# Three graph-convolution layers with layer norm, residuals and an edge-attention aggregation

A Trainium2 kernel in raw Bass, and a series of changes to it. Each change is traced through the code, then its result is given.

Each layer walks `NT` node tiles through `drive`, with `U = 3` rotating slots for most of its SBUF buffers and for `psA` and `psB`. The sync engine loads and stores tiles, Pool gathers neighbour rows by indirect DMA, PE transposes and multiplies in `psA` and `psB`, and ACT and DVE copy, normalise and add between them. Most hand-overs are semaphores of the `Layer` class whose awaited counts grow with the tile number; a few, such as `ln2_aggr` and `sc_made`, stand outside it. Where the flag read by `is_general` is set, a fallback loop first goes over `EC` chunks of 128 edges, gathering running maxima and sums from `maxden` and `sums_tab[k]`, updating them on DVE and scattering them back. In that loop `g.got`, `g.dve` and `g.put` tie the gathers, the 17 counted DVE steps and the scatters together.

## The inputs

The reference program's inputs, by name, type and shape:

~~~text
x: float32 [50000, 256]
src: int32 [50000]
dst: int32 [50000]
edge_attr_64: float32 [50000, 64]
L0_gnn_W1l: float32 [256, 256]
L0_gnn_b1: float32 [256]
L0_gnn_W1r: float32 [256, 256]
L0_gnn_W2l: float32 [256, 256]
L0_gnn_b2: float32 [256]
L0_gnn_W2r: float32 [256, 256]
L1_gnn_W: float32 [256, 256]
L1_gnn_A: float32 [1, 576]
~~~

## The kernel

This version passes the check below. Parts that the changes do not touch are left out, as marked.

~~~python
from contextlib import ExitStack
import numpy as np
import concourse.bass as bass
from concourse import mybir
F32 = mybir.dt.float32
BF16 = mybir.dt.bfloat16
I32 = mybir.dt.int32
ALU = mybir.AluOpType
ACT = mybir.ActivationFunctionType
AX_X = mybir.AxisListType.X
P = 128
U = 3
LN_G = 5
WIN = 256
CH = 64
KCH = WIN // CH
SLOTS = WIN // P
TG = 100
GR = 4
PAD_DST = 52000
SKIP = 1.0e6
BIG = 1.0e30
EPS = 1e-5
ALPHA = 0.2
LQ = 17
class Step:
    def __init__(self, i, j, n, u):
        self.i, self.j, self.n, self.u = i, j, n, u
        self.t = i * u + j
    def at(self, d):
        return Step(self.i + (self.j + d) // self.u, (self.j + d) % self.u, self.n, self.u)
    @property
    def real(self):
        return not isinstance(self.t, int) or 0 <= self.t < self.n
    @property
    def reuse(self):
        return not isinstance(self.t, int) or self.t >= self.u
def drive(eng, n, u, body, lead=1, flush=2):
    m = (n - 1 - u) // u
    for t in range(-lead, u):
        body(Step(t // u, t % u, n, u))
    with eng.Fori(1, m) as i:
        for j in range(u):
            body(Step(i, j, n, u))
    for t in range(u * m, n + flush):
        body(Step(t // u, t % u, n, u))
def uses(n, u, j):
    return (n - j + u - 1) // u
def gnn_program(nc, x, src, dst, edge_attr, W1l, b1, W1r, W2l, b2, W2r, W, A, out):
    N, D = x.shape
    E = src.shape[0]
    ED = edge_attr.shape[1]
    H = D // P
    NT = (N + P - 1) // P
    TAIL = N - (NT - 1) * P
    NP = NT * P
    EC = (E + P - 1) // P
    ETAIL = E - (EC - 1) * P
    EB = 4
    SR = TG * GR * 2
    LB = (NT - 1) // LN_G
# ... lines 62 to 64 left out
    with ctx:
        def sb(name, shape, dt=F32):
            return ctx.enter_context(nc.sbuf_tensor(name, shape, dt))
        def sem(name):
            return ctx.enter_context(nc.semaphore(name))
        def dram(name, shape, dt=F32):
            return nc.dram_tensor(name, shape, dt, kind="Internal")
# ... lines 72 to 92 left out
        PADS = SR * CH - E
# ... lines 94 to 96 left out
        w_nat = sb("w_nat", [P, 5, H, D])
        w_T = sb("w_T", [P, 5, H, D])
        bias_full = sb("bias_full", [P, 2, D])
        bias_rest = sb("bias_rest", [P, 2, D])
# ... lines 101 to 104 left out
        a_edge = sb("a_edge", [P, ED])
        v_rows = sb("v_rows", [P, 2, D])
        src_rows = sb("src_rows", [P, EB, P], I32)
        dst_rows = sb("dst_rows", [P, EB, P], I32)
# ... lines 109 to 139 left out
        ln_x = sb("ln_x", [P, U, LN_G, D])
        ln_h = sb("ln_h", [P, U, LN_G, D])
        ln_st = sb("ln_st", [P, U, LN_G, 6])
        ln_mv = sb("ln_mv", [P, U, LN_G, 2])
        ln_sd = sb("ln_sd", [P, U, LN_G])
        ln_rs = sb("ln_rs", [P, U, LN_G])
        ln_nm = sb("ln_nm", [P, U, LN_G])
        idx_t = sb("idx_t", [P, U, SLOTS], I32)
        own = sb("own", [P, U, D])
        res = sb("res", [P, U, D])
        rows = sb("rows", [P, U, SLOTS, D])
        sel = sb("sel", [P, U, SLOTS, P])
        oper = sb("oper", [P, U, 2 * D])
        h_out = sb("h_out", [P, U, D])
        x_out = sb("x_out", [P, U, D])
        t_st = sb("t_st", [P, U, 6])
        t_mv = sb("t_mv", [P, U, 2])
        t_sd = sb("t_sd", [P, U])
        t_rs = sb("t_rs", [P, U])
        t_nm = sb("t_nm", [P, U])
        prod = sb("prod", [P, 2, D])
        t_sc = sb("t_sc", [P, U, 2])
        score_c = sb("score_c", [P, 2, EB * P])
        score_r = edge_f
        idx_l = sb("idx_l", [P, 2, 2, LQ], I32)
        got_l = sb("got_l", [P, 2, 2, LQ])
        ea = sb("ea", [P, 2, LQ, ED])
        ea_p = sb("ea_p", [P, LQ, ED])
        ea_r = sb("ea_r", [P, LQ])
        g_idx = sb("g_idx", [P, 2], I32)
        g_msg = sb("g_msg", [P, D])
        g_acc = sb("g_acc", [P, D])
        g_md = sb("g_md", [P, 2])
# ... lines 173 to 188 left out
        psA = [ctx.enter_context(nc.psum_tensor(f"psA{j}", [P, 512], F32)) for j in range(U)]
        psB = [ctx.enter_context(nc.psum_tensor(f"psB{j}", [P, 512], F32)) for j in range(U)]
        psX = ctx.enter_context(nc.psum_tensor("psX", [P, 512], F32))
        psY = ctx.enter_context(nc.psum_tensor("psY", [P, 512], F32))
        banks = [psA[0], psA[1], psA[2], psB[0], psB[1]]
        s_const = sem("s_const")
        s_w = sem("s_w")
# ... lines 196 to 206 left out
        s_flag = sem("s_flag")
        s_turn = sem("s_turn")
        s_pl = sem("s_pl")
        ln_ld = [sem(f"ln_ld{j}") for j in range(U)]
# ... lines 211 to 218 left out
        def link(eng, ins, s=s_dv, count=dve_n):
            count[0] += 1
            ins.then_inc(s, 1)
            eng.wait_ge(s, count[0])
        class Layer:
            def __init__(self, k):
                self.k = k
                self.idx = sem(f"idx_copied{k}")
                self.own_ld = [sem(f"own_ld{k}_{j}") for j in range(U)]
                self.res_ld = [sem(f"res_ld{k}_{j}") for j in range(U)]
                self.rows_ld = [sem(f"rows_ld{k}_{j}") for j in range(U)]
                self.h_st = [sem(f"h_st{k}_{j}") for j in range(U)]
                self.x_st = [sem(f"x_st{k}_{j}") for j in range(U)]
                self.sel = sem(f"sel_made{k}")
                self.transposed = sem(f"own_transposed{k}")
                self.aggregated = sem(f"aggregated{k}")
                self.oper = sem(f"operands_copied{k}")
                self.dense = sem(f"dense{k}")
                self.h = sem(f"h_made{k}")
                self.x = sem(f"x_made{k}")
                self.ready = sem(f"windows_ready{k}")
        L = [Layer(k) for k in range(3)]
        ln2_stats = sem("ln2_stats")
        ln2_aggr = sem("ln2_aggr")
        ln2_std = sem("ln2_std")
        ln2_rcp = sem("ln2_rcp")
        ln2_scale = sem("ln2_scale")
        sc_prod = sem("sc_prod")
        sc_made = sem("sc_made")
# ... lines 248 to 260 left out
        def table_written(eng, k):
            if k == 0:
                for j in range(U):
                    eng.wait_ge(ln_stored[j], 16 * uses(LB + 1, U, j) + 16 * (j == 0))
            else:
                for j in range(U):
                    eng.wait_ge(L[k - 1].h_st[j], 16 * uses(NT, U, j))
        class General:
            def __init__(self, k):
                self.init = sem(f"g_init{k}")
                self.iv = sem(f"g_iv{k}")
                self.pool = sem(f"g_pool{k}")
                self.got = sem(f"g_got{k}")
                self.put = sem(f"g_put{k}")
                self.dve = sem(f"g_dve{k}")
                self.pe = sem(f"g_pe{k}")
                self.act = sem(f"g_act{k}")
                self.den = sem(f"g_den{k}")
                self.fin = sem(f"g_fin{k}")
        GEN = [General(k) for k in range(3)]
        GDV = 17
        def general_sync(sp, k):
            g = GEN[k]
            sp.wait_ge(g.iv, 1)
            sp.dma_start(sums_tab[k][:, :].rearrange("(t p) d -> p t d", p=P),
                         zeros[:, :].unsqueeze(1).to_broadcast([P, NT, D])).then_inc(g.init, 16)
            sp.dma_start(maxden[:, :].rearrange("(t p) d -> p t d", p=P),
                         g_init[:, :].unsqueeze(1).to_broadcast([P, NT, 2]),
                         allow_slow_non_contiguous=True).then_inc(g.init, 16)
            sp.wait_ge(g.put, 32 * EC)
            sp.dma_start(g_all[:, :, :], maxden[:, :].rearrange("(t p) d -> p t d", p=P),
                         allow_slow_non_contiguous=True).then_inc(g.den, 16)
        def general_pool(pool, k):
            g = GEN[k]
            pool.wait_ge(g.init, 32)
            last_row = pool.to_reg(NP - 1)
            with pool.Fori(0, EC) as c:
                nc.gpsimd.tensor_copy(g_idx[:, 0:1], src_c[:, bass.ds(c, 1)])
                nc.gpsimd.tensor_copy(g_idx[:, 1:2], dst_c[:, bass.ds(c, 1)]).then_inc(g.pool, 1)
                pool.wait_ge(g.pool, c + 1)
                pool.sem_inc(s_turn, 1)
                for buf, tab, n in ((g_msg, rows_tab[k], 0), (g_md, maxden, 1), (g_acc, sums_tab[k], 1)):
                    nc.gpsimd.indirect_dma_start(
                        out=buf[:, :], out_offset=None, in_=tab[:, :],
                        in_offset=bass.IndirectOffsetOnAxis(ap=g_idx[:, n:n + 1], axis=0),
                        bounds_check=last_row, oob_is_err=False).then_inc(g.got, 16)
                pool.wait_ge(g.dve, GDV * (c + 1))
                pool.sem_inc(s_turn, 1)
                for buf, tab in ((g_mdn, maxden), (g_new, sums_tab[k])):
                    nc.gpsimd.indirect_dma_start(
                        out=tab[:, :], out_offset=bass.IndirectOffsetOnAxis(ap=g_to[:, 0:1], axis=0),
                        in_=buf[:, :], in_offset=None,
                        bounds_check=last_row, oob_is_err=False).then_inc(g.put, 16)
                pool.wait_ge(g.put, 32 * (c + 1))
            pool.wait_ge(g.put, 32 * EC)
            nc.gpsimd.memset(idx_c[:, :, :], SKIP)
            nc.gpsimd.memset(loc_c[:, :, :], -1.0).then_inc(g.pool, 1)
            pool.wait_ge(g.pool, EC + 1)
            nc.gpsimd.iota(idx_c[:, 0, 0:NT], pattern=[[P, NT]], base=0,
                           channel_multiplier=1).then_inc(g.fin, 1)
        def general_tensor(pe, k):
            g = GEN[k]
            with pe.Fori(0, EC) as c:
                pe.wait_ge(g.dve, GDV * c + 2)
                nc.tensor.transpose(psX[:, 0:P], g_wide[:, 0, :], ident[:, :])
                nc.tensor.transpose(psX[:, P:2 * P], g_wide[:, 1, :], ident[:, :]).then_inc(g.pe, 1)
                pe.wait_ge(g.dve, GDV * c + 11)
                pe.wait_ge(g.got, 48 * (c + 1))
                nc.tensor.matmul(psY[:, 0:D], g_wt[:, :], g_msg[:, :], start=True, stop=True)
                nc.tensor.matmul(psY[:, D:D + 1], g_wt[:, :], ones[:, 0:1], start=True,
                                 stop=True).then_inc(g.pe, 1)
        def general_scalar(act, k):
            g = GEN[k]
            with act.Fori(0, EC) as c:
                act.wait_ge(g.dve, GDV * c + 10)
                nc.scalar.activation(g_ex[:, :], g_df[:, :], ACT.Exp).then_inc(g.act, 1)
        def general_vector(dve, k):
            g = GEN[k]
# ... lines 339 to 342 left out
            nc.vector.memset(g_md[:, :], 0.0)
            if k < 2:
                nc.vector.memset(logit_c[:, :], 0.0)
            nc.vector.drain().then_inc(g.iv, 1)
            dve.wait_ge(g.iv, 2)
            with dve.Fori(0, EC) as c:
                n = [0]
                def step(ins, wait=True):
                    n[0] += 1
                    ins.then_inc(g.dve, 1)
                    if wait:
                        dve.wait_ge(g.dve, GDV * c + n[0])
                step(nc.vector.tensor_scalar(g_wide[:, 0, :], dst_f[:, bass.ds(c, 1)].to_broadcast([P, P]), 0.0,
                                             None, ALU.add), False)
                step(nc.vector.tensor_copy(g_wide[:, 1, :], logit_c[:, bass.ds(c, 1)].to_broadcast([P, P])), False)
                step(nc.vector.tensor_copy(g_dst[:, 0:1], dst_f[:, bass.ds(c, 1)]), False)
                step(nc.vector.tensor_copy(g_dst[:, 1:2], logit_c[:, bass.ds(c, 1)]))
                dve.wait_ge(g.pe, 2 * c + 1)
                step(nc.vector.tensor_scalar(g_eq[:, :], psX[:, 0:P], g_dst[:, 0:1], None, ALU.is_equal))
                nc.vector.tensor_scalar(g_t1[:, :], g_eq[:, :], -1.0, BIG, ALU.add, ALU.mult)
                step(nc.vector.tensor_tensor(g_t2[:, :], g_eq[:, :], psX[:, P:2 * P], ALU.mult))
                step(nc.vector.tensor_tensor(g_t1[:, :], g_t1[:, :], g_t2[:, :], ALU.add))
                step(nc.vector.tensor_reduce(g_mx[:, :], g_t1[:, :], AX_X, ALU.max))
                dve.wait_ge(g.got, 48 * (c + 1))
                step(nc.vector.tensor_tensor(g_mdn[:, 0:1], g_mx[:, :], g_md[:, 0:1], ALU.max))
                nc.vector.tensor_tensor(g_df[:, 0:1], g_dst[:, 1:2], g_mdn[:, 0:1], ALU.subtract)
                step(nc.vector.tensor_tensor(g_df[:, 1:2], g_md[:, 0:1], g_mdn[:, 0:1], ALU.subtract))
                dve.wait_ge(g.act, c + 1)
                step(nc.vector.tensor_scalar(g_wt[:, :], g_eq[:, :], g_ex[:, 0:1], None, ALU.mult))
                step(nc.vector.tensor_tensor(g_t2[:, :], g_eq[:, :], lower[:, :], ALU.mult))
                step(nc.vector.tensor_reduce(g_rk[:, :], g_t2[:, :], AX_X, ALU.max))
                step(nc.vector.scalar_tensor_tensor(g_to_f[:, 0:1], g_rk[:, :], SKIP, g_dst[:, 0:1],
                                                    ALU.mult, ALU.add))
                step(nc.vector.tensor_copy(g_to[:, 0:1], g_to_f[:, 0:1]))
                dve.wait_ge(g.pe, 2 * c + 2)
                step(nc.vector.scalar_tensor_tensor(g_new[:, :], g_acc[:, :], g_ex[:, 1:2], psY[:, 0:D],
                                                    ALU.mult, ALU.add))
                step(nc.vector.scalar_tensor_tensor(g_mdn[:, 1:2], g_md[:, 1:2], g_ex[:, 1:2],
                                                    psY[:, D:D + 1], ALU.mult, ALU.add), False)
                assert n[0] == GDV
                dve.wait_ge(g.put, 32 * (c + 1))
            dve.wait_ge(g.den, 16)
            dve.wait_ge(g.fin, 1)
            nc.vector.tensor_scalar(g_all[:, :, 1], g_all[:, :, 1], 0.5, None, ALU.max).then_inc(g.fin, 1)
            dve.wait_ge(g.fin, 2)
            nc.vector.reciprocal(wgt_c[:, 0, 0:NT], g_all[:, :, 1])
            nc.vector.tensor_copy(loc_c[:, 0, 0:NT], part_n[:, 0:1].to_broadcast([P, NT])).then_inc(g.fin, 1)
            dve.wait_ge(g.fin, 3)
        def is_general(eng):
            eng.wait_ge(s_flag, 1)
            return eng.value_load(general_i[0:1, 0:1], min_val=0, max_val=1) != 0
        def layer_sync(sp, k):
            y = L[k]
            def load(T):
                if not T.real:
                    return
                if k < 2:
                    if T.reuse:
                        sp.wait_ge(y.transposed, T.t - U + 1)
                    sp.dma_start(own[:, T.j, :], rows_tab[k][bass.ds(T.t * P, P), :]).then_inc(y.own_ld[T.j], 16)
                if k > 0:
                    if T.reuse:
                        sp.wait_ge(y.x, T.t - U + 1)
                    last = isinstance(T.t, int) and T.t == NT - 1
                    n = TAIL if last and k == 1 else P
                    tab = x if k == 1 else x1_tab
                    sp.dma_start(res[0:n, T.j, :], tab[bass.ds(T.t * P, n), :]).then_inc(y.res_ld[T.j], 16)
            def store_h(T):
                sp.wait_ge(y.h, T.t + 1)
                sp.dma_start(rows_tab[k + 1][bass.ds(T.t * P, P), :], h_out[:, T.j, :]).then_inc(y.h_st[T.j], 16)
            def store_x(T):
                last = isinstance(T.t, int) and T.t == NT - 1
                n = TAIL if last and k == 2 else P
                tab = x1_tab if k == 1 else out
                sp.wait_ge(y.x, T.t + 1)
                sp.dma_start(tab[bass.ds(T.t * P, n), :], x_out[0:n, T.j, :]).then_inc(y.x_st[T.j], 16)
            def body(T):
                if T.real and k > 0:
                    store_x(T)
                load(T.at(U))
                if T.real and k == 0:
                    store_h(T)
                if k == 1 and T.at(-1).real:
                    store_h(T.at(-1))
            table_written(sp, k)
            if k == 2:
# ... lines 429 to 433 left out
        def layer_pool(pool, k, tab):
            y = L[k]
            last_row = pool.to_reg(NP - 1)
            def body(T):
                if not T.real:
                    return
                if T.reuse:
                    pool.wait_ge(y.aggregated, T.t - U + 1)
                    pool.sem_inc(s_turn, 1)
                nc.gpsimd.tensor_copy(idx_t[:, T.j, :], idx_c[:, :, bass.ds(T.t, 1)].rearrange("p s o -> p (s o)"))\
                    .then_inc(y.idx, 1)
                pool.wait_ge(y.idx, T.t + 1)
                pool.sem_inc(s_turn, 1)
                for s in range(SLOTS):
                    nc.gpsimd.indirect_dma_start(
                        out=rows[:, T.j, s, :], out_offset=None, in_=tab[:, :],
                        in_offset=bass.IndirectOffsetOnAxis(ap=idx_t[:, T.j, s:s + 1], axis=0),
                        bounds_check=last_row, oob_is_err=False).then_inc(y.rows_ld[T.j], 16)
            pool.wait_ge(y.ready, 1)
            drive(pool, NT, U, body, lead=0, flush=0)
        def layer_tensor(pe, k):
            y = L[k]
            left, right = ((0, 1), (2, 3), (4, None))[k]
            def first(T):
                if k < 2:
                    pe.wait_ge(y.own_ld[T.j], 16 * (T.i + 1))
                    for f in range(H):
                        last = nc.tensor.transpose(psA[T.j][:, D + f * P:D + (f + 1) * P],
                                                   own[:, T.j, f * P:(f + 1) * P], ident[:, :])
                    last.then_inc(y.transposed, 1)
                pe.wait_ge(y.rows_ld[T.j], 32 * (T.i + 1))
                pe.wait_ge(y.sel, T.t + 1)
                for f in range(H):
                    for s in range(SLOTS):
                        last = nc.tensor.matmul(psA[T.j][:, f * P:(f + 1) * P],
                                                rows[:, T.j, s, f * P:(f + 1) * P], sel[:, T.j, s, :],
                                                start=(s == 0), stop=(s == SLOTS - 1))
                last.then_inc(y.aggregated, 1)
            def second(T):
                if T.reuse:
                    pe.wait_ge(y.x if k else y.h, T.t - U + 1)
                pe.wait_ge(y.oper, T.t + 1)
                if k < 2:
                    nc.tensor.matmul(psB[T.j][:, 0:D], ones_b[:, :], bias_rows[:, k, :], start=True, stop=False)
                    for f in range(H):
                        nc.tensor.matmul(psB[T.j][:, 0:D], oper[:, T.j, D + f * P:D + (f + 1) * P],
                                         w_T[:, right, f, :], start=False, stop=False)
                for f in range(H):
                    last = nc.tensor.matmul(psB[T.j][:, 0:D], oper[:, T.j, f * P:(f + 1) * P], w_T[:, left, f, :],
                                            start=(k == 2 and f == 0), stop=(f == H - 1))
                last.then_inc(y.dense, 1)
            def body(T):
                if T.at(1).real:
                    first(T.at(1))
                if T.real:
                    second(T)
            if k:
                pe.wait_ge(L[k - 1].x if k == 2 else L[k - 1].h, NT)
            drive(pe, NT, U, body, lead=1, flush=0)
        def layer_scalar(act, k):
            y = L[k]
            def body(T):
                N1 = T.at(1)
                if N1.real:
                    act.wait_ge(y.aggregated, N1.t + 1)
                    if N1.reuse:
                        act.wait_ge(y.dense, N1.t - U + 1)
                    n = 2 * D if k < 2 else D
                    nc.scalar.activation(oper[:, N1.j, 0:n], psA[N1.j][:, 0:n], ACT.Copy).then_inc(y.oper, 1)
                if k == 1 and T.real:
                    act.wait_ge(ln2_aggr, T.t + 1)
                    nc.scalar.activation(t_sd[:, T.j:T.j + 1], t_mv[:, T.j, 1:2], ACT.Sqrt,
                                         bias=eps[:, 0:1]).then_inc(ln2_std, 1)
                B1 = T.at(-1)
                if k == 1 and B1.real:
                    act.wait_ge(ln2_scale, B1.t + 1)
                    if B1.reuse:
                        act.wait_ge(y.h_st[B1.j], 16 * B1.i)
                        act.wait_ge(sc_made, B1.t - U + 1)
                    nc.scalar.activation(h_out[:, B1.j, :], x_out[:, B1.j, :], ACT.Relu,
                                         bias=t_nm[:, B1.j:B1.j + 1],
                                         scale=t_rs[:, B1.j:B1.j + 1]).then_inc(y.h, 1)
            if k:
                act.wait_ge(L[k - 1].dense, NT)
            if k == 1:
                table_written(act, 1)
            drive(act, NT, U, body, lead=1, flush=1)
        def layer_vector(dve, k):
            y = L[k]
            def select(T):
                if T.reuse:
                    dve.wait_ge(y.aggregated, T.t - U + 1)
                for s in range(SLOTS):
                    last = nc.vector.tensor_scalar(sel[:, T.j, s, :], iota_n[:, :], loc_c[:, s, bass.ds(T.t, 1)],
                                                   wgt_c[:, s, bass.ds(T.t, 1)], ALU.is_equal, ALU.mult)
                last.then_inc(y.sel, 1)
            def relu(T):
                dve.wait_ge(y.dense, T.t + 1)
                if T.reuse:
                    dve.wait_ge(y.h_st[T.j], 16 * T.i)
                nc.vector.tensor_scalar(h_out[:, T.j, :], psB[T.j][:, 0:D], 0.0, None, ALU.max).then_inc(y.h, 1)
            def add_residual(T):
                dve.wait_ge(y.dense, T.t + 1)
                dve.wait_ge(y.res_ld[T.j], 16 * (T.i + 1))
                if T.reuse:
                    dve.wait_ge(y.x_st[T.j], 16 * T.i)
                    if k == 1:
                        dve.wait_ge(y.h, T.t - U + 1)
                nc.vector.tensor_tensor(x_out[:, T.j, :], psB[T.j][:, 0:D], res[:, T.j, :], ALU.add).then_inc(y.x, 1)
            def scale(T):
                dve.wait_ge(ln2_std, T.t + 1)
                nc.vector.reciprocal(t_rs[:, T.j:T.j + 1], t_sd[:, T.j:T.j + 1]).then_inc(ln2_rcp, 1)
                dve.wait_ge(ln2_rcp, T.t + 1)
                nc.vector.scalar_tensor_tensor(t_nm[:, T.j:T.j + 1], t_mv[:, T.j, 0:1], -1.0,
                                               t_rs[:, T.j:T.j + 1], ALU.mult, ALU.mult).then_inc(ln2_scale, 1)
            def keep_scores(T):
                dve.wait_ge(sc_made, T.t + 1)
                nc.vector.tensor_scalar(score_c[:, :, bass.ds(T.t, 1)].rearrange("p a o -> p (a o)"),
                                        t_sc[:, T.j, :], 0.0, None, ALU.add)
            def scores(T):
                dve.wait_ge(y.h, T.t + 1)
                for a in range(2):
                    last = nc.vector.tensor_tensor_reduce(out=prod[:, a, :], in0=h_out[:, T.j, :], in1=v_rows[:, a, :],
                                                          scale=1.0, scalar=0.0, op0=ALU.mult, op1=ALU.add,
                                                          accum_out=t_sc[:, T.j, a:a + 1])
                last.then_inc(sc_made, 1)
            def body(T):
                if k == 1 and T.at(-1).real:
                    scale(T.at(-1))
                if T.at(2).real:
                    select(T.at(2))
                if k == 0 and T.real:
                    relu(T)
                if k and T.real:
                    add_residual(T)
                if k == 1 and T.at(-2).real:
                    scores(T.at(-2))
                if k == 1 and T.real:
                    dve.wait_ge(y.x, T.t + 1)
                    nc.vector.bn_stats(t_st[:, T.j, :], x_out[:, T.j, :]).then_inc(ln2_stats, 1)
                    dve.wait_ge(ln2_stats, T.t + 1)
                if k == 1 and T.at(-2).real:
                    keep_scores(T.at(-2))
                if k == 1 and T.real:
                    nc.vector.bn_aggr(t_mv[:, T.j, :], t_st[:, T.j, :]).then_inc(ln2_aggr, 1)
            if k:
                dve.wait_ge(L[k - 1].dense, NT)
            if k == 2:
                for j in range(U):
                    dve.wait_ge(L[1].x_st[j], 16 * uses(NT, U, j))
            drive(dve, NT, U, body, lead=2, flush=2)
        def ln_rows(T):
            last = isinstance(T.t, int) and T.t == LB
            return (1, TAIL) if last else (LN_G, P)
        def ln_slice(tab, T):
            g, n = ln_rows(T)
            return tab[bass.ds(T.t * (LN_G * P), g * n), :].rearrange("(g p) d -> p g d", p=n)
        def ln_sync(sp):
            def load(T):
                if not T.real:
                    return
                g, n = ln_rows(T)
                if T.reuse:
                    sp.wait_ge(ln_done, T.t - U + 1)
                sp.dma_start(ln_x[0:n, T.j, 0:g, :], ln_slice(x, T)).then_inc(ln_ld[T.j], 16)
            def body(T):
                if not T.real:
                    return
                load(T.at(U))
                g, n = ln_rows(T)
                sp.wait_ge(ln_done, T.t + 1)
                sp.dma_start(ln_slice(rows_tab[0], T), ln_h[0:n, T.j, 0:g, :]).then_inc(ln_stored[T.j], 16)
# ... lines 606 to 610 left out
        def ln_vector(dve):
            def body(T):
                if T.real:
                    dve.wait_ge(ln_ld[T.j], 16 * (T.i + 1))
                    g, n = ln_rows(T)
                    for a in range(g):
                        last = nc.vector.bn_stats(ln_st[0:n, T.j, a, :], ln_x[0:n, T.j, a, :])
                    last.then_inc(ln_stats, 1)
                    dve.wait_ge(ln_stats, T.t + 1)
                B = T.at(-1)
                if B.real:
                    g, n = ln_rows(B)
                    dve.wait_ge(ln_std, B.t + 1)
                    if B.reuse:
                        dve.wait_ge(ln_done, B.t - U + 1)
                    nc.vector.reciprocal(ln_rs[0:n, B.j, 0:g], ln_sd[0:n, B.j, 0:g]).then_inc(ln_rcp, 1)
                    dve.wait_ge(ln_rcp, B.t + 1)
                    nc.vector.scalar_tensor_tensor(ln_nm[0:n, B.j, 0:g], ln_mv[0:n, B.j, 0:g, 0], -1.0,
                                                   ln_rs[0:n, B.j, 0:g], ALU.mult, ALU.mult).then_inc(ln_scale, 1)
                if T.real:
                    g, n = ln_rows(T)
                    for a in range(g):
                        last = nc.vector.bn_aggr(ln_mv[0:n, T.j, a, :], ln_st[0:n, T.j, a, :])
                    last.then_inc(ln_aggr, 1)
            drive(dve, LB + 1, U, body, lead=0, flush=1)
        def ln_scalar(act):
            def body(T):
                if T.real:
                    g, n = ln_rows(T)
                    act.wait_ge(ln_aggr, T.t + 1)
                    nc.scalar.activation(ln_sd[0:n, T.j, 0:g], ln_mv[0:n, T.j, 0:g, 1], ACT.Sqrt,
                                         bias=eps[0:n, 0:1]).then_inc(ln_std, 1)
                B = T.at(-1)
                if B.real:
                    g, n = ln_rows(B)
                    act.wait_ge(ln_scale, B.t + 1)
                    if B.reuse:
                        act.wait_ge(ln_stored[B.j], 16 * B.i + 16 * (B.j == 0))
                    for a in range(g):
                        last = nc.scalar.activation(ln_h[0:n, B.j, a, :], ln_x[0:n, B.j, a, :], ACT.Relu,
                                                    bias=ln_nm[0:n, B.j, a:a + 1], scale=ln_rs[0:n, B.j, a:a + 1])
                    last.then_inc(ln_done, 1)
            act.wait_ge(s_const, 1)
            drive(act, LB + 1, U, body, lead=0, flush=1)
        LN = EC // LQ
        LDV = 5
        def logits_sync(sp):
            def load(q, j, last):
                if last:
                    sp.dma_start(ea[:, j, 0:LQ - 1, :],
                                 edge_attr[bass.ds(q * (LQ * P), (LQ - 1) * P), :].rearrange("(c p) d -> p c d", p=P))\
                        .then_inc(l_ea[j], 16)
                    sp.dma_start(ea[0:ETAIL, j, LQ - 1, :], edge_attr[E - ETAIL:E, :]).then_inc(l_ea[j], 16)
                else:
                    sp.dma_start(ea[:, j, :, :],
                                 edge_attr[bass.ds(q * (LQ * P), LQ * P), :].rearrange("(c p) d -> p c d", p=P))\
                        .then_inc(l_ea[j], 16)
# ... lines 668 to 676 left out
        def logits_pool(pool):
            last_row = pool.to_reg(EB * P * P - 1)
            def step(i, j, q, reuse):
                if reuse:
                    pool.wait_ge(l_dv, LDV * (q - 1))
                    pool.sem_inc(s_turn, 1)
                nc.gpsimd.tensor_copy(idx_l[:, j, 0, :], src_c[:, bass.ds(q * LQ, LQ)])
                nc.gpsimd.tensor_copy(idx_l[:, j, 1, :], dst_c[:, bass.ds(q * LQ, LQ)]).then_inc(l_idx, 1)
                pool.wait_ge(l_idx, q + 1)
                pool.sem_inc(s_turn, 1)
                for a, tab in enumerate((score_src, score_dst)):
                    for c in range(LQ):
                        nc.gpsimd.indirect_dma_start(
                            out=got_l[:, j, a, c:c + 1], out_offset=None, in_=tab[:, :],
                            in_offset=bass.IndirectOffsetOnAxis(ap=idx_l[:, j, a, c:c + 1], axis=0),
                            bounds_check=last_row, oob_is_err=False).then_inc(l_got[j], 16)
            pool.wait_ge(s_score_st, 32 * EB)
            step(0, 0, 0, False)
# ... lines 695 to 699 left out
        def logits_vector(dve):
            def step(i, j, q, last):
                n = [0]
                def chain(ins):
                    n[0] += 1
                    ins.then_inc(l_dv, 1)
                    dve.wait_ge(l_dv, LDV * q + n[0])
                dve.wait_ge(l_ea[j], 16 * (i + 1) + (16 if last else 0))
                chain(nc.vector.tensor_tensor(ea_p[:, :, :], ea[:, j, :, :],
                                              a_edge[:, :].unsqueeze(1).to_broadcast([P, LQ, ED]), ALU.mult))
                chain(nc.vector.tensor_reduce(ea_r[:, :], ea_p[:, :, :], AX_X, ALU.add))
                dve.wait_ge(l_got[j], 2 * LQ * 16 * (i + 1))
                chain(nc.vector.tensor_tensor(got_l[:, j, 0, :], got_l[:, j, 0, :], got_l[:, j, 1, :], ALU.add))
                chain(nc.vector.tensor_tensor(got_l[:, j, 0, :], got_l[:, j, 0, :], ea_r[:, :], ALU.add))
                chain(nc.vector.scalar_tensor_tensor(logit_c[:, bass.ds(q * LQ, LQ)], got_l[:, j, 0, :], ALPHA,
                                                     got_l[:, j, 0, :], ALU.mult, ALU.max))
# ... lines 716 to 719 left out
        def flat(t):
            return t[:, :, :].rearrange("p g w -> p (g w)")
        def spread(dve, last_of_run, total):
            link(dve, nc.vector.tensor_tensor_scan(flat(total)[:, ::-1], flat(next_w)[:, ::-1],
                                                   flat(last_of_run)[:, ::-1], 0.0, ALU.mult, ALU.max))
        SPLIT = [(g, s) for g in range(GR) for s in range(SLOTS)]
        def to_columns_tensor(pe, source, bank0, bank1):
            for g, s in SPLIT:
                bank = (bank0, bank1)[s]
                last = nc.tensor.transpose(bank[:, g * TG:(g + 1) * TG], source[:, g, s * P:(s + 1) * P],
                                           ident[0:TG, 0:TG])
            last.then_inc(s_tp, 1)
        TP_SRC, TP_DST, TP_W, TP_V, TP_FIRST, TP_IDX, TP_LOC, TP_WGT, TP_TALLY, TP_SOFT = range(1, 11)
# ... lines 733 to 780 left out
        def _(pool):
            pool_n = [0]
            def chain(ins):
                link(pool, ins, s_pl, pool_n)
# ... lines 785 to 811 left out
            for tab, buf in ((dst_pad, dst_w), (src_pad, src_w)):
                for g in range(GR):
                    for c in range(KCH):
                        nc.gpsimd.indirect_dma_start(
                            out=buf[:, g, c * CH:(c + 1) * CH], out_offset=None, in_=tab[:, :],
                            in_offset=bass.IndirectOffsetOnAxis(ap=chunk[:, g, c:c + 1], axis=0),
                            bounds_check=last_chunk, oob_is_err=False).then_inc(s_win, 16)
            general = is_general(pool)
            for k in range(3):
# ... lines 821 to 823 left out
                if k == 2:
                    pool.wait_ge(s_lst, 16)
                    for g in range(GR):
                        for c in range(KCH):
                            nc.gpsimd.indirect_dma_start(
                                out=logit_w[:, g, c * CH:(c + 1) * CH], out_offset=None, in_=logit_tab[:, :],
                                in_offset=bass.IndirectOffsetOnAxis(ap=chunk[:, g, c:c + 1], axis=0),
                                bounds_check=last_chunk, oob_is_err=False).then_inc(s_lw, 16)
                with pool.If(general):
                    general_pool(pool, k)
# ... lines 834 to 836 left out
        @block.scalar
        def _(act):
            ln_scalar(act)
            general = is_general(act)
            for k in range(3):
                if k == 2:
                    act.wait_ge(s_ex, 1)
                    nc.scalar.activation(flat(run_b), flat(run_a), ACT.Exp).then_inc(s_ex, 1)
                with act.If(general):
                    general_scalar(act, k)
                layer_scalar(act, k)
        @block.tensor
        def _(pe):
# ... lines 850 to 878 left out
            to_columns_tensor(pe, weight_w, psB[1], psB[2])
            nc.tensor.matmul(psX[0:1, 0:2], ones[0:TG, 0:1], tally[:, :], start=True, stop=True).then_inc(s_tp, 1)
            general = is_general(pe)
            for k in range(3):
# ... lines 883 to 902 left out
            def mark(ins, s):
                ins.then_inc(s, 1)
# ... lines 905 to 1023 left out
_INS = ['x', 'src', 'dst', 'edge_attr_64', 'L0_gnn_W1l', 'L0_gnn_b1', 'L0_gnn_W1r', 'L0_gnn_W2l', 'L0_gnn_b2',
        'L0_gnn_W2r', 'L1_gnn_W', 'L1_gnn_A']
def kernel(**inputs):
# ... lines 1027 to 1030 left out
    for name in _INS:
        a = np.ascontiguousarray(inputs[name])
        arrays[f"in_{name}"] = a
        args.append(nc.dram_tensor(f"in_{name}", a.shape, mybir.dt.from_np(a.dtype), kind="ExternalInput").ap())
    shape = inputs['x'].shape
    args.append(nc.dram_tensor("out", tuple(shape), F32, kind="ExternalOutput").ap())
# ... lines 1037 to 1040 left out
~~~

## The check

Each version is built for the chip and then run in the instruction-level simulator with its race detector on. The run must end, and the outputs must be finite and agree with the reference within bounds. A version can fail by a data race (a PSUM bank conflict among them), a semaphore race, a deadlock, NaN or inf, wrong values, a read of memory that it has not written, or a refusal by the build. The simulator fills memory that was never written with NaN and refuses most reads of bytes that still belong to an earlier tile.

## Change 1, to the kernel above

This one passes the check and is taken as given; some later changes start from it.

~~~diff
--- before.py
+++ after.py
@@ -311,7 +311,6 @@
                         out=tab[:, :], out_offset=bass.IndirectOffsetOnAxis(ap=g_to[:, 0:1], axis=0),
                         in_=buf[:, :], in_offset=None,
                         bounds_check=last_row, oob_is_err=False).then_inc(g.put, 16)
-                pool.wait_ge(g.put, 32 * (c + 1))
             pool.wait_ge(g.put, 32 * EC)
             nc.gpsimd.memset(idx_c[:, :, :], SKIP)
             nc.gpsimd.memset(loc_c[:, :, :], -1.0).then_inc(g.pool, 1)
@@ -352,6 +351,7 @@
                     ins.then_inc(g.dve, 1)
                     if wait:
                         dve.wait_ge(g.dve, GDV * c + n[0])
+                dve.wait_ge(g.put, 32 * c)
                 step(nc.vector.tensor_scalar(g_wide[:, 0, :], dst_f[:, bass.ds(c, 1)].to_broadcast([P, P]), 0.0,
                                              None, ALU.add), False)
                 step(nc.vector.tensor_copy(g_wide[:, 1, :], logit_c[:, bass.ds(c, 1)].to_broadcast([P, P])), False)
@@ -380,7 +380,6 @@
                 step(nc.vector.scalar_tensor_tensor(g_mdn[:, 1:2], g_md[:, 1:2], g_ex[:, 1:2],
                                                     psY[:, D:D + 1], ALU.mult, ALU.add), False)
                 assert n[0] == GDV
-                dve.wait_ge(g.put, 32 * (c + 1))
             dve.wait_ge(g.den, 16)
             dve.wait_ge(g.fin, 1)
             nc.vector.tensor_scalar(g_all[:, :, 1], g_all[:, :, 1], 0.5, None, ALU.max).then_inc(g.fin, 1)
~~~

## Change 2, on top of change 1

~~~diff
--- before.py
+++ after.py
@@ -149,7 +149,8 @@
         res = sb("res", [P, U, D])
         rows = sb("rows", [P, U, SLOTS, D])
         sel = sb("sel", [P, U, SLOTS, P])
-        oper = sb("oper", [P, U, 2 * D])
+        own_T = sb("own_T", [P, U, D])
+        agg_T = sb("agg_T", [P, U, D])
         h_out = sb("h_out", [P, U, D])
         x_out = sb("x_out", [P, U, D])
         t_st = sb("t_st", [P, U, 6])
@@ -157,7 +158,7 @@
         t_sd = sb("t_sd", [P, U])
         t_rs = sb("t_rs", [P, U])
         t_nm = sb("t_nm", [P, U])
-        prod = sb("prod", [P, 2, D])
+        prod = sb("prod", [P, D])
         t_sc = sb("t_sc", [P, U, 2])
         score_c = sb("score_c", [P, 2, EB * P])
         score_r = edge_f
@@ -232,7 +233,8 @@
                 self.sel = sem(f"sel_made{k}")
                 self.transposed = sem(f"own_transposed{k}")
                 self.aggregated = sem(f"aggregated{k}")
-                self.oper = sem(f"operands_copied{k}")
+                self.own_T = sem(f"own_T_copied{k}")
+                self.agg_T = sem(f"agg_T_copied{k}")
                 self.dense = sem(f"dense{k}")
                 self.h = sem(f"h_made{k}")
                 self.x = sem(f"x_made{k}")
@@ -295,6 +297,8 @@
             pool.wait_ge(g.init, 32)
             last_row = pool.to_reg(NP - 1)
             with pool.Fori(0, EC) as c:
+                pool.wait_ge(g.put, 32 * c)
+                pool.sem_inc(s_turn, 1)
                 nc.gpsimd.tensor_copy(g_idx[:, 0:1], src_c[:, bass.ds(c, 1)])
                 nc.gpsimd.tensor_copy(g_idx[:, 1:2], dst_c[:, bass.ds(c, 1)]).then_inc(g.pool, 1)
                 pool.wait_ge(g.pool, c + 1)
@@ -471,14 +475,15 @@
             def second(T):
                 if T.reuse:
                     pe.wait_ge(y.x if k else y.h, T.t - U + 1)
-                pe.wait_ge(y.oper, T.t + 1)
                 if k < 2:
+                    pe.wait_ge(y.own_T, T.t + 1)
                     nc.tensor.matmul(psB[T.j][:, 0:D], ones_b[:, :], bias_rows[:, k, :], start=True, stop=False)
                     for f in range(H):
-                        nc.tensor.matmul(psB[T.j][:, 0:D], oper[:, T.j, D + f * P:D + (f + 1) * P],
-                                         w_T[:, right, f, :], start=False, stop=False)
+                        nc.tensor.matmul(psB[T.j][:, 0:D], own_T[:, T.j, f * P:(f + 1) * P], w_T[:, right, f, :],
+                                         start=False, stop=False)
+                pe.wait_ge(y.agg_T, T.t + 1)
                 for f in range(H):
-                    last = nc.tensor.matmul(psB[T.j][:, 0:D], oper[:, T.j, f * P:(f + 1) * P], w_T[:, left, f, :],
+                    last = nc.tensor.matmul(psB[T.j][:, 0:D], agg_T[:, T.j, f * P:(f + 1) * P], w_T[:, left, f, :],
                                             start=(k == 2 and f == 0), stop=(f == H - 1))
                 last.then_inc(y.dense, 1)
             def body(T):
@@ -497,8 +502,12 @@
                     act.wait_ge(y.aggregated, N1.t + 1)
                     if N1.reuse:
                         act.wait_ge(y.dense, N1.t - U + 1)
-                    n = 2 * D if k < 2 else D
-                    nc.scalar.activation(oper[:, N1.j, 0:n], psA[N1.j][:, 0:n], ACT.Copy).then_inc(y.oper, 1)
+                    nc.scalar.activation(agg_T[:, N1.j, :], psA[N1.j][:, 0:D], ACT.Copy).then_inc(y.agg_T, 1)
+                if k == 0 and T.real:
+                    act.wait_ge(y.dense, T.t + 1)
+                    if T.reuse:
+                        act.wait_ge(y.h_st[T.j], 16 * T.i)
+                    nc.scalar.activation(h_out[:, T.j, :], psB[T.j][:, 0:D], ACT.Relu).then_inc(y.h, 1)
                 if k == 1 and T.real:
                     act.wait_ge(ln2_aggr, T.t + 1)
                     nc.scalar.activation(t_sd[:, T.j:T.j + 1], t_mv[:, T.j, 1:2], ACT.Sqrt,
@@ -526,11 +535,11 @@
                     last = nc.vector.tensor_scalar(sel[:, T.j, s, :], iota_n[:, :], loc_c[:, s, bass.ds(T.t, 1)],
                                                    wgt_c[:, s, bass.ds(T.t, 1)], ALU.is_equal, ALU.mult)
                 last.then_inc(y.sel, 1)
-            def relu(T):
-                dve.wait_ge(y.dense, T.t + 1)
+            def copy_own(T):
+                dve.wait_ge(y.transposed, T.t + 1)
                 if T.reuse:
-                    dve.wait_ge(y.h_st[T.j], 16 * T.i)
-                nc.vector.tensor_scalar(h_out[:, T.j, :], psB[T.j][:, 0:D], 0.0, None, ALU.max).then_inc(y.h, 1)
+                    dve.wait_ge(y.dense, T.t - U + 1)
+                nc.vector.tensor_copy(own_T[:, T.j, :], psA[T.j][:, D:2 * D]).then_inc(y.own_T, 1)
             def add_residual(T):
                 dve.wait_ge(y.dense, T.t + 1)
                 dve.wait_ge(y.res_ld[T.j], 16 * (T.i + 1))
@@ -552,7 +561,7 @@
             def scores(T):
                 dve.wait_ge(y.h, T.t + 1)
                 for a in range(2):
-                    last = nc.vector.tensor_tensor_reduce(out=prod[:, a, :], in0=h_out[:, T.j, :], in1=v_rows[:, a, :],
+                    last = nc.vector.tensor_tensor_reduce(out=prod[:, :], in0=h_out[:, T.j, :], in1=v_rows[:, a, :],
                                                           scale=1.0, scalar=0.0, op0=ALU.mult, op1=ALU.add,
                                                           accum_out=t_sc[:, T.j, a:a + 1])
                 last.then_inc(sc_made, 1)
@@ -561,8 +570,8 @@
                     scale(T.at(-1))
                 if T.at(2).real:
                     select(T.at(2))
-                if k == 0 and T.real:
-                    relu(T)
+                if k < 2 and T.at(1).real:
+                    copy_own(T.at(1))
                 if k and T.real:
                     add_residual(T)
                 if k == 1 and T.at(-2).real:
~~~

The change splits `oper` into `own_T` and `agg_T`, moves layer 0's ReLU to `layer_scalar`, shrinks `prod` to one row and adds a `g.put` wait in `general_pool`. Two things are to be checked: whether the reads of `psA[T.j]` in `copy_own` and `layer_scalar` are ordered against that bank's writes, and whether both reductions in `scores` may write `prod` with no wait between.

Each `psA` tile is `[P, 512]` of `F32`, 2048 bytes per partition: one bank. In `first(T)` PE transposes into columns from `D` up and posts `y.transposed`. It then waits for `y.rows_ld[T.j]` and `y.sel` and writes the columns below `D` with matmuls. ACT's copy waits for `y.aggregated`, and `second(T)` waits for `y.agg_T`, so that read sits between PE's writes.

For the first `U` tiles DVE's `copy_own` waits only for `y.transposed`; later ones add `y.dense` of tile `T.t - U`, which says nothing of this tile's matmuls. With `lead=2`, DVE issues `select(0)`, `select(1)`, then `copy_own(0)`, and `y.sel` reaches 1 after `select(0)`. PE's matmuls can therefore write `psA[0]` while `copy_own(0)` reads it. Disjoint columns do not help: the Trainium skill, "PSUM — Partial Sum Buffer", forbids two engines in one bank and quadrant at once, and both span 128 partitions.

In `scores` both passes write the same `prod` row, and only the second posts `sc_made`: a second fault. It belongs to `k == 1`, so the layer 0 collision on `psA` is met first.

Verdict: it fails with a data race.

Result: the version failed with a data race.

~~~text
PsumBankConflict: PSUM bank conflict (core 0): PE WRITE(psA0) and the earlier DVE READ(psA0) both use PSUM bank 0, partitions 0-31, and nothing orders them: the earlier instruction is DVE instruction #1021 and engine PE is only synchronized with DVE instructions through #1018. Two engines may not access one 2048-byte PSUM bank within the same 32-partition quadrant at the same time, reads included and whether or not their bytes overlap (here partitions 0-127 on DVE and 0-127 on PE): the bank is one single-ported RAM per partition and the hardware does not arbitrate. On trn2 the NEFF runs to completion and NRT reports TRAINIUM_NC_ERROR_TYPE_PSUM_COLLISION (NRT_EXEC_COMPLETED_WITH_ERR, code 1004), a colliding read can return corrupted data and a colliding Activation or DVE write is mostly dropped; measured for every pairing of a PE write, an Activation read or write and a DVE read or write in one block, clean across quadrants and across banks. Order the two with a semaphore wait, or put them on different banks. (neuron-cc's scheduler fences such pairs, in a pass concourse does not run; Tile serializes the accesses to each PSUM bank.)
[cut]
~~~

## Change 3, to the kernel above

~~~diff
--- before.py
+++ after.py
@@ -295,6 +295,8 @@
             pool.wait_ge(g.init, 32)
             last_row = pool.to_reg(NP - 1)
             with pool.Fori(0, EC) as c:
+                pool.wait_ge(g.put, 32 * c)
+                pool.sem_inc(s_turn, 1)
                 nc.gpsimd.tensor_copy(g_idx[:, 0:1], src_c[:, bass.ds(c, 1)])
                 nc.gpsimd.tensor_copy(g_idx[:, 1:2], dst_c[:, bass.ds(c, 1)]).then_inc(g.pool, 1)
                 pool.wait_ge(g.pool, c + 1)
@@ -311,7 +313,6 @@
                         out=tab[:, :], out_offset=bass.IndirectOffsetOnAxis(ap=g_to[:, 0:1], axis=0),
                         in_=buf[:, :], in_offset=None,
                         bounds_check=last_row, oob_is_err=False).then_inc(g.put, 16)
-                pool.wait_ge(g.put, 32 * (c + 1))
             pool.wait_ge(g.put, 32 * EC)
             nc.gpsimd.memset(idx_c[:, :, :], SKIP)
             nc.gpsimd.memset(loc_c[:, :, :], -1.0).then_inc(g.pool, 1)
~~~

The change moves the wait on `g.put` in `general_pool` from the end of each iteration to the top, followed by an increment of `s_turn`. Two things are to be checked: whether the gathers from `maxden` and `sums_tab[k]` follow the landing of all earlier scatters, and whether `g_idx`, `g_md` and `g_acc` are rewritten only after their last readers finish.

Each iteration issues two scatters, one into `maxden` and one into `sums_tab[k]`, and each posts 16 on `g.put`. Before iteration `c` Pool has issued `2 * c` of them, so `pool.wait_ge(g.put, 32 * c)` asks for their whole total. By the Trainium skill, "DMA: Bandwidth & Descriptors", the full increment means the data has landed. The three gathers come later in Pool's program, so they read landed rows. At `c = 0` the count is 0, and `pool.wait_ge(g.init, 32)` covers both table fills. The last pair is covered by `pool.wait_ge(g.put, 32 * EC)` after the loop.

`g_idx` is read by the gathers, which post 48 on `g.got`; `g_md` and `g_acc` are read by DVE. DVE waits for `48 * (c + 1)` before step 9, and its reads of `g_md` and `g_acc` are steps 9, 10, 16 and 17. Pool waits for `GDV * (c + 1)`, all 17 steps, before the scatters. The next `tensor_copy` into `g_idx` and the next gathers follow that wait, so no reader is still active.

Verdict: it passes the check.

Result: the version passed the check.

## Change 4, on top of change 1

~~~diff
--- before.py
+++ after.py
@@ -157,7 +157,7 @@
         t_sd = sb("t_sd", [P, U])
         t_rs = sb("t_rs", [P, U])
         t_nm = sb("t_nm", [P, U])
-        prod = sb("prod", [P, 2, D])
+        prod = sb("prod", [P, D])
         t_sc = sb("t_sc", [P, U, 2])
         score_c = sb("score_c", [P, 2, EB * P])
         score_r = edge_f
@@ -295,6 +295,8 @@
             pool.wait_ge(g.init, 32)
             last_row = pool.to_reg(NP - 1)
             with pool.Fori(0, EC) as c:
+                pool.wait_ge(g.put, 32 * c)
+                pool.sem_inc(s_turn, 1)
                 nc.gpsimd.tensor_copy(g_idx[:, 0:1], src_c[:, bass.ds(c, 1)])
                 nc.gpsimd.tensor_copy(g_idx[:, 1:2], dst_c[:, bass.ds(c, 1)]).then_inc(g.pool, 1)
                 pool.wait_ge(g.pool, c + 1)
@@ -552,7 +554,7 @@
             def scores(T):
                 dve.wait_ge(y.h, T.t + 1)
                 for a in range(2):
-                    last = nc.vector.tensor_tensor_reduce(out=prod[:, a, :], in0=h_out[:, T.j, :], in1=v_rows[:, a, :],
+                    last = nc.vector.tensor_tensor_reduce(out=prod[:, :], in0=h_out[:, T.j, :], in1=v_rows[:, a, :],
                                                           scale=1.0, scalar=0.0, op0=ALU.mult, op1=ALU.add,
                                                           accum_out=t_sc[:, T.j, a:a + 1])
                 last.then_inc(sc_made, 1)
~~~

The change adds a wait on `g.put` and an increment of `s_turn` at the top of the `general_pool` loop, and shrinks `prod` to one row shared by both reductions in `scores`. Two things are to be checked: whether the two reductions may write `prod` with no wait between them, and whether each gather from `maxden` and `sums_tab[k]` follows the preceding scatters' completion.

In `scores(T)` the loop `for a in range(2):` issues two `tensor_tensor_reduce` instructions on DVE, and both now have `out=prod[:, :]`, the same `D` floats in every partition. The wait ahead of them, `dve.wait_ge(y.h, T.t + 1)`, is on ACT's write of `h_out`. The first reduction posts nothing; only `last.then_inc(sc_made, 1)` follows, attached to the second. No count therefore stands between the two writes. The Trainium skill, "VectorE: DVE Perf Modes", says the pipeline drain is not a data-visibility fence, so queue order does not stand in for a semaphore. The pair is unordered for the race detector. The sums go to separate `t_sc` columns and no printed line reads `prod`, so these scores would not suffer on a chip; the check's rule is what breaks.

Two scatters of 16 make 32 per iteration on `g.put`. `pool.wait_ge(g.put, 32 * c)` precedes the gathers in Pool's program and needs every earlier scatter, so that place holds. The overlapping writes of `prod` remain a data race.

Verdict: it fails with a data race.

Result: the version failed with a data race.

~~~text
RaceCondition: Single-core race (core 0)
WRITE(prod) without proper synchronization with prior op WRITE(prod) which is DVE instruction #2211, but this WRITE is only synchronized with DVE instructions through #2206.
Prior Instruction I-3507 : DVE TENSOR_TENSOR_REDUCE wait:S[h_made1]>=1 out=[dt.float32@prod_set:[[256, 128], [1, 256]], dt.float32@t_sc_set:[[6, 128], [1, 1]]] in=[dt.float32@h_out_set:[[768, 128], [1, 256]], dt.float32@v_rows_set:[[512, 128], [1, 256]], 0, 1] isa_opcode=174 verify=True op_name=TENSOR_TENSOR_REDUCE rd1_en=True subdim=0 shape=CustomDveShape.TTSS imm2=0.0 row=1 perf_max=0 stateful=False 
[cut]
~~~

## Change 5, on top of change 3

~~~diff
--- before.py
+++ after.py
@@ -157,7 +157,7 @@
         t_sd = sb("t_sd", [P, U])
         t_rs = sb("t_rs", [P, U])
         t_nm = sb("t_nm", [P, U])
-        prod = sb("prod", [P, 2, D])
+        prod = sb("prod", [P, D])
         t_sc = sb("t_sc", [P, U, 2])
         score_c = sb("score_c", [P, 2, EB * P])
         score_r = edge_f
@@ -313,6 +313,7 @@
                         out=tab[:, :], out_offset=bass.IndirectOffsetOnAxis(ap=g_to[:, 0:1], axis=0),
                         in_=buf[:, :], in_offset=None,
                         bounds_check=last_row, oob_is_err=False).then_inc(g.put, 16)
+                pool.wait_ge(g.put, 32 * (c + 1))
             pool.wait_ge(g.put, 32 * EC)
             nc.gpsimd.memset(idx_c[:, :, :], SKIP)
             nc.gpsimd.memset(loc_c[:, :, :], -1.0).then_inc(g.pool, 1)
@@ -353,6 +354,7 @@
                     ins.then_inc(g.dve, 1)
                     if wait:
                         dve.wait_ge(g.dve, GDV * c + n[0])
+                dve.wait_ge(g.put, 32 * c)
                 step(nc.vector.tensor_scalar(g_wide[:, 0, :], dst_f[:, bass.ds(c, 1)].to_broadcast([P, P]), 0.0,
                                              None, ALU.add), False)
                 step(nc.vector.tensor_copy(g_wide[:, 1, :], logit_c[:, bass.ds(c, 1)].to_broadcast([P, P])), False)
@@ -554,7 +556,7 @@
             def scores(T):
                 dve.wait_ge(y.h, T.t + 1)
                 for a in range(2):
-                    last = nc.vector.tensor_tensor_reduce(out=prod[:, a, :], in0=h_out[:, T.j, :], in1=v_rows[:, a, :],
+                    last = nc.vector.tensor_tensor_reduce(out=prod[:, :], in0=h_out[:, T.j, :], in1=v_rows[:, a, :],
                                                           scale=1.0, scalar=0.0, op0=ALU.mult, op1=ALU.add,
                                                           accum_out=t_sc[:, T.j, a:a + 1])
                 last.then_inc(sc_made, 1)
~~~

The change restores the end-of-iteration `g.put` wait in `general_pool`, adds one at the loop top in `general_vector`, and gives both reductions in `scores` a single-row `prod`. Two things are to be checked: whether every `g.put` count waited for is reached by scatters that can already issue, and whether consecutive writes of `prod` are safe with no semaphore wait between them.

Pool's scatters in iteration `c` need `g.dve` at `GDV * (c + 1)`. DVE posts those 17 increments before its own `dve.wait_ge(g.put, 32 * (c + 1))`, so nothing that releases the scatters lies behind that wait. Once both have landed, `g.put` stands at `32 * (c + 1)`, which satisfies Pool's end wait and DVE's. The next top waits, on both engines, ask for that same value, and 0 in the first iteration. Every count is reachable and no circle closes.

`prod` is now `[P, D]`, and `scores(T)` writes it twice, for `a = 0` and `a = 1`. Consecutive tiles are separated: `keep_scores` waits for `sc_made` at `T.t + 1` before the next `scores` starts. Inside one tile the `a = 0` reduction carries no `then_inc`, and no wait comes between it and `a = 1`, so the second write covers the same bytes with only DVE issue order between them. No printed line reads `prod`, so a chip's scores would be unharmed, yet the detector has two unordered writes in layer 1's first `scores`.

Verdict: it fails with a data race.

Result: the version failed with a data race.

~~~text
RaceCondition: Single-core race (core 0)
WRITE(prod) without proper synchronization with prior op WRITE(prod) which is DVE instruction #2211, but this WRITE is only synchronized with DVE instructions through #2206.
Prior Instruction I-3522 : DVE TENSOR_TENSOR_REDUCE wait:S[h_made1]>=1 out=[dt.float32@prod_set:[[256, 128], [1, 256]], dt.float32@t_sc_set:[[6, 128], [1, 1]]] in=[dt.float32@h_out_set:[[768, 128], [1, 256]], dt.float32@v_rows_set:[[512, 128], [1, 256]], 0, 1] isa_opcode=174 verify=True op_name=TENSOR_TENSOR_REDUCE rd1_en=True subdim=0 shape=CustomDveShape.TTSS imm2=0.0 row=1 perf_max=0 stateful=False 
[cut]
~~~
